# A change to a kernel

A Trainium2 kernel in Tile. Each change is traced through the code before it is run; then its result is given, and at the end why.

## The kernel

This version passes the check below. Parts that the changes do not touch are left out, as marked.

~~~python
from contextlib import ExitStack
import concourse.bass as bass
import concourse.tile as tile
from concourse.ap import dram_disjoint_views
from concourse import mybir
from concourse.masks import make_identity
from concourse._compat import with_exitstack
F32 = mybir.dt.float32
I32 = mybir.dt.int32
AF = mybir.ActivationFunctionType
ALU = mybir.AluOpType
AX = mybir.AxisListType
PSUM = bass.MemoryType.PSUM
DRAM = bass.MemoryType.DRAM
P = 128
B, S, D = 8, 256, 128
NH, HD = 16, 8
E = 8
SL = P // B
NT = S // SL
TB = 4
NB = NT // TB
BW = TB * P
CT = TB * SL
F0, F1 = 512, 256
CHUNKS = [(0, 4), (4, 4), (8, 4), (12, 2), (14, 2)]
CAP = B * S // E
EPS = 1e-5
QSCALE = 1.0 / HD**0.5
class Weave:
    def __init__(self):
        self.free = dict.fromkeys(("pe", "act", "dve", "pool", "sp"), 0.0)
        self.done = {}
        self.now = 0.0
        self.streams, self.at, self.nexts = [], [], []
    def also(self, engine, us, lag=0.2):
        self.free[engine] = max(self.now, self.free[engine]) + us
        return self.free[engine] + lag
    def mark(self, key, us=None):
        self.done[key] = self.now if us is None else us
    def spawn(self, stream):
        self.streams.append(stream)
        self.at.append(self.now)
        self.nexts.append(next(stream, None))
    def run(self, streams):
        for s in streams:
            self.spawn(s)
        streams, at, nexts = self.streams, self.at, self.nexts
        while any(n is not None for n in nexts):
            best = None
            for i, n in enumerate(nexts):
# ... lines 52 to 59 left out
                else:
                    continue
                if best is None or (start, at[i]) < best[:2]:
                    best = start, at[i], i
            start, _, i = best
            if nexts[i][0] in self.free:
                engine, us, lag = (*nexts[i], 0.2)[:3]
                self.free[engine] = start + us
                start += us + lag
# ... lines 69 to 71 left out
def kernel_body(ctx: ExitStack, tc: tile.TileContext, a: dict, out: bass.AP):
    nc = tc.nc
    act, dve, pe, pool = nc.scalar, nc.vector, nc.tensor, nc.gpsimd
    const = ctx.enter_context(tc.tile_pool(name="const", bufs=1))
    work = ctx.enter_context(tc.tile_pool(name="work", bufs=2))
    small = ctx.enter_context(tc.tile_pool(name="small", bufs=3))
    psum = {}
    x = const.tile([P, NT, D], F32, name="x")
    first = CHUNKS[0][1]
    nc.sync.dma_start(out=x[:, :first, :], in_=a["x"][:, :first, :])
    def load(name, cols, queue=nc.sync):
        t = const.tile([P, cols], F32, name=f"w_{name}")
        queue.dma_start(out=t, in_=a[name])
        return t
# ... lines 86 to 88 left out
    W1 = const.tile([D, E, F1], F32, name="w_W1")
    W2 = const.tile([P, E, F1 // P, D], F32, name="w_W2")
    ident = const.tile([P, P], F32, name="ident")
    make_identity(nc, ident)
    ones = const.tile([P, P], F32, name="ones")
    pool.memset(ones, 1.0)
    mean_col = const.tile([P, 1], F32, name="mean_col")
    pool.memset(mean_col, 1.0 / D)
    eps5 = const.tile([P, 1], F32, name="eps5")
    pool.memset(eps5, EPS)
    eps6 = const.tile([P, 1], F32, name="eps6")
    pool.memset(eps6, 1e-6)
    rev = const.tile([P, E], F32, name="rev")
    for e in range(E):
        pool.memset(rev[:, e : e + 1], float(E - e))
    earlier = const.tile([P, P], F32, name="earlier")
# ... lines 105 to 108 left out
    row = const.tile([P, 4], I32, name="row")
    pool.iota(row, pattern=[[0, 4]], base=0, channel_multiplier=1)
    col = const.tile([P, 4], I32, name="col")
    pool.iota(col, pattern=[[1, 4]], base=0, channel_multiplier=0)
    dve.tensor_scalar(row, row, 3, 3, ALU.logical_shift_right, ALU.bitwise_and)
    part = const.tile([P, 4], F32, name="part")
    dve.tensor_tensor(part, row, col, ALU.is_equal)
    dve.tensor_scalar(part, part, QSCALE, None, ALU.mult)
    x1 = const.tile([P, NT, D], F32, name="x1")
    zero = const.tile([P, 4 * D], F32, name="zero")
    pool.memset(zero, 0.0)
    rows0 = load("rows0", 5 * D + NH + 1, act)
    wqT, wkT, wvT, woT, b2 = (rows0[:, i * D : (i + 1) * D] for i in range(5))
    b2 = b2[:E, :]
    wbT, rms_w = rows0[:, 5 * D : 5 * D + NH], rows0[:, 5 * D + NH :]
    rows1 = const.tile([P, 7 * D + E], F32, name="w_rows1")
    wq1, wk1, wv1, w_out, b_out, gamma, beta = (rows1[:, i * D : (i + 1) * D] for i in range(7))
    Wg = rows1[:, 7 * D :]
    def slots_of(n):
        return (2 * n * P + E * (P - 1)) // P
    def bank(tag, bufs, shape, name):
        return psum["pool"].tile(shape, F32, tag=tag, name=name, bufs=bufs)
    def misc(shape, name):
        return bank("misc", psum["misc"], shape, name)
    def bc(t, n):
        return t.unsqueeze(len(t.shape)).to_broadcast([*t.shape, n])
    def bc_mid(t, n):
        return t.unsqueeze(1).to_broadcast([t.shape[0], n, t.shape[1]])
    def stats(src, n, name, space=small, tag=""):
        mv = space.tile([P, n, 2], F32, name=f"mv{name}", tag=f"mv{n}{tag}")
        for i in range(n):
            st = small.tile([P, 6], F32, name=f"st{name}_{i}", tag="st", bufs=4)
            dve.bn_stats(st, src[:, i, :])
            dve.bn_aggr(mv[:, i, :], st)
        rstd = space.tile([P, n], F32, name=f"rstd{name}", tag=f"rstd{n}{tag}")
        act.activation(rstd, mv[:, :, 1], AF.Sqrt, bias=eps5)
        rs = space.tile([P, n], F32, name=f"rs{name}", tag=f"rs{n}{tag}")
        dve.reciprocal(rs, rstd)
        return mv, rs
    def normalized(dst, src, n, name):
        mv, rs = stats(src, n, name)
        off = small.tile([P, n], F32, name=f"off{name}", tag=f"off{n}")
        dve.scalar_tensor_tensor(off, mv[:, :, 0], -1.0, rs, ALU.mult, ALU.mult)
        for i in range(n):
            act.activation(
                dst[:, i, :], src[:, i, :], AF.Identity, bias=off[:, i : i + 1], scale=rs[:, i : i + 1]
            )
    def softmax(lg, n, name, space=small, bufs=None):
        mx = space.tile([P, n], F32, name=f"mx{name}", tag=f"mx{n}", bufs=bufs)
        dve.tensor_reduce(mx, lg, AX.X, ALU.max)
        d = space.tile([P, n, E], F32, name=f"sd{name}", tag=f"sd{n}", bufs=bufs)
        dve.tensor_tensor(d, lg, bc(mx, E), ALU.subtract)
        ex = space.tile([P, n, E], F32, name=f"ex{name}", tag=f"ex{n}", bufs=bufs)
        act.activation(ex, d, AF.Exp)
        sm = space.tile([P, n], F32, name=f"sm{name}", tag=f"sm{n}", bufs=bufs)
        dve.tensor_reduce(sm, ex, AX.X, ALU.add)
        rc = space.tile([P, n], F32, name=f"rc{name}", tag=f"rc{n}", bufs=bufs)
        dve.reciprocal(rc, sm)
        p = space.tile([P, n, E], F32, name=f"p{name}", tag=f"p{n}", bufs=bufs)
        dve.tensor_tensor(p, ex, bc(rc, E), ALU.mult)
        return p
    def first_max(p, n, name, space=small, bufs=None, tag=""):
        mx = space.tile([P, n], F32, name=f"fm{name}", tag=f"fm{n}", bufs=bufs)
        dve.tensor_reduce(mx, p, AX.X, ALU.max)
        eq = space.tile([P, n, E], F32, name=f"fe{name}", tag=f"fe{n}", bufs=bufs)
        dve.tensor_tensor(eq, p, bc(mx, E), ALU.is_equal)
        rk = space.tile([P, n, E], F32, name=f"fr{name}", tag=f"fr{n}", bufs=bufs)
        dve.tensor_tensor(rk, eq, bc_mid(rev, n), ALU.mult)
        m2 = space.tile([P, n], F32, name=f"fn{name}", tag=f"fn{n}", bufs=bufs)
        dve.tensor_reduce(m2, rk, AX.X, ALU.max)
        oh = space.tile([P, n, E], F32, name=f"oh{name}", tag=f"oh{n}{tag}", bufs=bufs)
        dve.tensor_tensor(oh, rk, bc(m2, E), ALU.is_equal)
        half = space.tile([P, n], F32, name=f"fh{name}", tag=f"fh{n}{tag}", bufs=bufs)
        dve.tensor_scalar(half, mx, 0.5, None, ALU.mult)
        return oh, half
    def run(g):
        for _ in g:
            pass
    def layer0():
        engines = {getattr(mybir.EngineType, e) for e in ("PE", "Activation", "DVE", "Pool", "SP")}
        with tc.tile_pool(name="scan", bufs=2) as scan, tc.tile_pool(
            name="dram", bufs=2, space=DRAM
        ) as dram, tc.tile_pool(name="moe", bufs=2) as moe, tc.manual_schedule(engines=engines):
            layer0_parts(scan, dram, moe)
    def layer0_parts(scan, dram, moe):
        weave = Weave()
        also, mark = weave.also, weave.mark
        sync = nc.sync
        xd = dram.tile([B, S, D], F32, name="xd", tag="xd", bufs=1)
        n_f = F0 // P
        n_c = len(CHUNKS)
        tile_no = const.tile([P, slots_of(NT)], F32, name="tile_no")
# ... lines 201 to 205 left out
        calls = {("in", c): CHUNKS[c] for c in (0, 1)}
        t0 = CHUNKS[2][0]
        calls["in", 2] = t0, NT - t0
        for c in range(n_c):
            calls["out", c] = CHUNKS[c]
        is_sorted = {("in", 2)} | {("out", c) for c in range(3)}
        chosen = {}
        def layer_norm(dst, t0, n, name, tag):
            mv = small.tile([P, n, 2], F32, name=f"mv{name}", tag=f"mv{n}{tag}", bufs=1)
            yield "dve", 0.45 * n
            for i in range(n):
                st = small.tile([P, 6], F32, name=f"st{name}_{i}", tag="st", bufs=4)
                dve.bn_stats(st, x[:, t0 + i, :])
                dve.bn_aggr(mv[:, i, :], st)
            yield "act", 0.3
            rstd = small.tile([P, n], F32, name=f"rstd{name}", tag=f"rstd{n}{tag}", bufs=1)
            act.activation(rstd, mv[:, :, 1], AF.Sqrt, bias=eps5)
            yield "dve", 0.3
            rs = small.tile([P, n], F32, name=f"rs{name}", tag=f"rs{n}{tag}", bufs=1)
            dve.reciprocal(rs, rstd)
            off = small.tile([P, n], F32, name=f"off{name}", tag=f"off{n}{tag}", bufs=1)
            dve.scalar_tensor_tensor(off, mv[:, :, 0], -1.0, rs, ALU.mult, ALU.mult)
            yield "act", 0.3 * n
            for i in range(n):
                act.activation(
                    dst[:, i, :], x[:, t0 + i, :], AF.Identity, bias=off[:, i : i + 1],
                    scale=rs[:, i : i + 1],
                )
        def gates(key):
            t0, n = calls[key]
            name = "g" + "".join(map(str, key))
            def own(shape, tag, dt=F32):
                return moe.tile(shape, dt, name=f"{tag}{name}", tag=f"{tag}{n}", bufs=1)
            def kept(shape, tag):
                return moe.tile(shape, F32, name=f"{tag}{name}", tag=f"{tag}{n}k", bufs=2)
            xn = moe.tile([P, n, D], F32, name=f"xn{name}", tag=f"xn{n}", bufs=1)
            lg = own([P, n, E], "lg")
            yield from layer_norm(xn, t0, n, name, "g")
            xTs = []
            for g in range(0, n, TB):
# ... lines 246 to 251 left out
                xT = work.tile([P, m * P], F32, name=f"xT{name}_{g}", tag=f"xT{m}{key in is_sorted}")
# ... lines 253 to 278 left out
            dve.tensor_tensor(p, ex, bc(rc, E), ALU.mult)
            def best(p, k):
                mx = own([P, n], f"fm{k}")
                dve.tensor_reduce(mx, p, AX.X, ALU.max)
# ... lines 283 to 308 left out
            for g in range(0, n, TB):
# ... lines 310 to 315 left out
                gT = work.tile([E, BW], F32, name=f"gT{name}_{g}", tag="gT", bufs=1)
# ... lines 317 to 325 left out
        def route(key):
# ... lines 327 to 332 left out
            def own(shape, tag, dt=F32, bufs=1):
                return moe.tile(shape, dt, name=f"{tag}{name}", tag=f"{tag}{n}", bufs=bufs)
# ... lines 335 to 347 left out
            pe.matmul(pc[:, 0, :], lhsT=earlier, rhs=src[:, n - 1, :], start=True, stop=True)
            pe.matmul(pc[:, 1, :], lhsT=ones, rhs=src[:, n - 1, :], start=True, stop=True)
            yield "dve", 1.2
            ti = own([P, E], "ti", I32)
            dve.tensor_scalar(ti, pc[:, 1, :], float(P - 1), None, ALU.add)
            tj = own([P, E], "tj", I32)
            dve.tensor_scalar(tj, ti, 7, None, ALU.logical_shift_right)
            ends = [own([P, E], f"end{i}") for i in range(3)]
            prev = tj
            for i, s in enumerate((1, 2, 4)):
                dve.tensor_tensor(ends[i][:, s:], prev[:, s:], prev[:, : E - s], ALU.add)
                dve.tensor_copy(ends[i][:, :s], prev[:, :s])
                prev = ends[i]
            end = ends[2]
            base = own([P, E], "base")
            dve.tensor_tensor(base, end, tj, ALU.subtract)
            base2 = own([P, E], "base2")
            dve.scalar_tensor_tensor(base2, base, float(P), pc[:, 0, :], ALU.mult, ALU.add)
            yield "dve", 5 * t
            at = own([P, n, E], "at")
            dve.scalar_tensor_tensor(at, src, -1.0, bc_mid(base2, n), ALU.add, ALU.add)
            slots = []
            for i in range(2):
                sel = own([P, n, E], "sel")
                dve.tensor_tensor(sel, at, c["o"][i], ALU.mult)
                slot = moe.tile([P, n], I32, name=f"slot{name}_{i}", tag=f"slot{i}_{n}", bufs=2)
                with nc.allow_low_precision("whole numbers below 4096"):
                    dve.tensor_reduce(slot, sel, AX.X, ALU.add)
                slots.append(slot)
            yield "dve", 0.9
# ... lines 378 to 380 left out
            )
            te = own([P, nt], "te")
            dve.tensor_reduce(te, past, AX.X, ALU.add)
            tei = moe.tile([P, nt], I32, name=f"tei{name}", tag=f"tei{n}", bufs=2)
            dve.tensor_scalar(tei, te, float(E - 1), None, ALU.min)
            c.update(slots=slots, te=tei)
            mark(("expert", key))
            views = dram_disjoint_views(dram_of[key][0], 2 * n)
# ... lines 389 to 397 left out
        def dram_rows(i, nt):
            wide = -(-nt // 4) * 4
            rows = [
                nc.dram_tensor(f"rows_{i}_{k}", [m * P, D], F32, kind="Internal").ap()
                for k, m in enumerate((wide, nt))
            ]
            act.dma_start(
                out=rows[0].rearrange("(p r w) d -> p r (w d)", p=P, w=4),
                in_=zero.unsqueeze(1).to_broadcast([P, wide // 4, 4 * D]),
            )
            return rows
        WB = 5
        uses = []
        loaded = []
        released = [0]
        def ahead():
            while len(loaded) < min(len(uses), released[0] + WB):
# ... lines 415 to 417 left out
                w = moe.tile([P, F0 + F0 + n_f], F32, name=f"w{len(loaded)}", tag="w", bufs=WB)
# ... lines 419 to 429 left out
        def first(w, f):
            return w[:, f * P : (f + 1) * P]
        def second(w, f):
            return w[:, F0 + f * D : F0 + (f + 1) * D]
        def bias(w, f):
            return w[:, 2 * F0 + f : 2 * F0 + f + 1]
        taken = [0]
        results = [0]
        def take():
            taken[0] += 1
            return loaded[taken[0] - 1]
        banks = [0]
        def h_bank(name, shape):
            k = banks[0]
            if k >= 3:
                yield "emptied", k - 3
            banks[0] += 1
            return k, lambda: bank("h", 3, shape, name)
        def emptying(k, us, f):
            yield "act", us
            f()
            mark(("emptied", k))
        products = {}
        def dense(key):
# ... lines 454 to 458 left out
            for e in range(E + 1):
# ... lines 460 to 467 left out
                for f in range(n_f):
# ... lines 469 to 474 left out
                    if e < E:
                        ph = new()
                        pe.matmul(ph[:, : n * P], lhsT=first(w, f), rhs=xT, start=True, stop=True)
                        h = work.tile([P, BW], F32, name=f"h{name}_{e}_{f}", tag="h", bufs=2 * n_f)
                        def relu(h=h, ph=ph, w=w, f=f):
                            act.activation(h[:, : n * P], ph[:, : n * P], AF.Relu, bias=bias(w, f))
# ... lines 481 to 508 left out
        def experts(key):
# ... lines 510 to 515 left out
            def fetch(g):
                if g < len(groups):
                    t, m = groups[g]
                    xs = moe.tile([P, TB, D], F32, name=f"xs{name}_{t}", tag="xs", bufs=2)
                    sync.dma_start(
                        out=xs[:, :m], in_=rows[t * P : (t + m) * P].rearrange("(q p) d -> p q d", p=P)
                    )
                    sources[g] = xs, m
                    return also("sp", 0.4, 2.5)
            def turn(g):
                if g < len(groups):
                    k, new = yield from h_bank(f"pt{name}_{g}", [P, TB, P])
                    yield "pe", 0.6, 0.05
                    xs, m = sources.pop(g)
                    pt = new()
                    for i in range(m):
                        pe.transpose(pt[:, i, :], xs[:, i, :], ident)
                    xT = moe.tile([P, TB, P], F32, name=f"xT{name}_{g}", tag="xsT", bufs=2)
                    weave.spawn(emptying(k, 0.6, lambda: act.copy(xT[:, :m], pt[:, :m])))
                    turned[g] = xT, k
            def store(k, y, py, t, m):
                yield "act", 0.6
                act.copy(y[:, :m], py[:, :m])
                mark(("evicted", k))
                yield "sp", 0.4, 2.5
                t0 = t - m + 1
                sync.dma_start(
                    out=ys[t0 * P : (t + 1) * P].rearrange("(q p) d -> p q d", p=P), in_=y[:, :m]
                )
                if t == nt - 1:
                    mark(("computed", key))
            def second_of(t, w, h, py, k):
# ... lines 548 to 554 left out
                if t % TB == TB - 1 or t == nt - 1:
                    m = t % TB + 1
                    y = moe.tile([P, TB, D], F32, name=f"y{name}_{t}", tag="y")
# ... lines 558 to 564 left out
            for t in range(nt):
# ... lines 566 to 580 left out
                h = work.tile([P, n_f, P], F32, name=f"h{name}_{t}", tag="h", bufs=2 * n_f)
                for f in range(n_f):
                    pe.matmul(ph[:, f, :], lhsT=first(w, f), rhs=xT[:, t % TB, :], start=True, stop=True)
                def relu(h=h, ph=ph, w=w):
                    for f in range(n_f):
                        act.activation(h[:, f, :], ph[:, f, :], AF.Relu, bias=bias(w, f))
# ... lines 587 to 593 left out
        def combining(key, parts):
# ... lines 595 to 599 left out
            for j in range(2 * n + 3):
                if j < 2 * n:
                    yield "pool", 1.3, 0
                    y = moe.tile([P, D], F32, name=f"yg{name}_{j}", tag="yg", bufs=6)
# ... lines 604 to 623 left out
        states, prepared = {}, {}
        MB = 6
        def preparing():
            for c in range(n_c):
                yield "x", ("in", c)
                yield from prepare(c)
        def prepare(c):
# ... lines 631 to 633 left out
            xn = work.tile([P, TB, D], F32, name=f"xn{name}", tag="xn0", bufs=1)
# ... lines 635 to 640 left out
            xT = scan.tile([P, BW], F32, name=f"xT{name}", tag="xTs", bufs=1)
            act.copy(xT[:, :w], pt[:, :n].rearrange("p a b -> p (a b)"))
            def by_batch(t):
                return t.rearrange("p b (c s) -> p c b s", s=SL)
            stored = []
            for i, (wT, m, f) in enumerate(
                ((wkT, P, AF.Silu), (wvT, P, AF.Silu), (wqT, P, AF.Silu), (wbT, NH, AF.Sigmoid))
            ):
                yield "pe", 0.22 * n
                pp = bank("mp", 1, [m, BW], f"pp{name}_{i}")
                pe.matmul(pp[:, :w], lhsT=wT, rhs=xT[:, :w], start=True, stop=True)
                yield "act", 0.2 + 0.15 * n
                tag = f"sp{i % 2 if i < 3 else 3}"
                sp = scan.tile([m, BW], F32, name=f"sp{name}_{i}", tag=tag, bufs=1)
                sp = sp[:, :w].rearrange("m (b t) -> m b t", b=B)
                act.activation(by_batch(sp), pp[:, :w].rearrange("p (c b s) -> p c b s", b=B, s=SL), f)
                dt = dram.tile([B, m, ct], F32, name=f"dt{name}_{i}", tag=f"dt{i}_{ct}")
                sync.dma_start(out=dt.rearrange("b m t -> m b t"), in_=sp)
                stored.append((dt, also("sp", 0.4, 2.8)))
            got = []
            if c:
                yield "states", CHUNKS[c - 1][0]
            for i, (dt, when) in enumerate(stored):
                yield "until", when
                yield "sp", 0.4, 0
                if i < 3:
                    t = scan.tile([P, HD, CT], F32, name=f"t{name}_{i}", tag=f"t{i}", bufs=1)
                    sync.dma_start(
                        out=t[:, :, :ct], in_=dt.rearrange("b (n h) t -> (b n) h t", h=HD)
                    )
                    t = t[:, :, :ct]
                else:
                    t = scan.tile([P, CT], F32, name=f"bt{name}", tag="bt")[:, :ct]
                    sync.dma_start(out=t, in_=dt.rearrange("b n t -> (b n) t"))
                got.append((t, weave.now + 2.8))
            (k, at_k), (v, at_v), (q, at_q), (bt, at_b) = got
            inv = []
            for i, (t, when) in enumerate(((k, at_k), (q, at_q))):
                yield "until", when
                yield "act", 0.2 + 0.14 * n
                sq = scan.tile([P, CT, HD], F32, name=f"sq{name}_{i}", tag="sq", bufs=1)[:, :ct]
                act.activation(sq.rearrange("p t h -> p h t"), t, AF.Square)
                yield "dve", 0.25 + 0.14 * n
                ss = small.tile([P, CT], F32, name=f"ss{name}_{i}", tag="ss")[:, :ct]
                dve.tensor_reduce(ss, sq, AX.X, ALU.add)
                sm = small.tile([P, CT], F32, name=f"sm{name}_{i}", tag="ssm")[:, :ct]
                dve.tensor_scalar(sm, ss, 1e-30, None, ALU.max)
                yield "act", 0.3
                nr = small.tile([P, CT], F32, name=f"nr{name}_{i}", tag="nr")[:, :ct]
                act.activation(nr, sm, AF.Sqrt)
                yield "dve", 0.3
                ne = small.tile([P, CT], F32, name=f"ne{name}_{i}", tag="ne")[:, :ct]
                dve.tensor_scalar(ne, nr, 1e-6, None, ALU.add)
                ri = small.tile([P, CT], F32, name=f"ri{name}_{i}", tag="ri")[:, :ct]
                dve.reciprocal(ri, ne)
                inv.append(ri)
            yield "until", at_b
# ... lines 698 to 700 left out
            kn = scan.tile([P, CT, HD + 1], F32, name=f"kn{name}", tag="kn")[:, :ct]
            dve.memset(kn[:, :, HD : HD + 1], -1.0)
            dve.tensor_tensor(kn[:, :, :HD], k.rearrange("p h t -> p t h"), bc(inv[0], HD), ALU.mult)
            yield "dve", 0.1 + 0.14 * n
            kb = scan.tile([P, CT, HD], F32, name=f"kb{name}", tag="kb")[:, :ct]
            dve.scalar_tensor_tensor(kb, kn[:, :, :HD], -1.0, bc(bt, HD), ALU.mult, ALU.mult)
            yield "dve", 0.1 + 0.2 * n
            qn = scan.tile([P, CT, HD], F32, name=f"qn{name}", tag="qn")[:, :ct]
            dve.tensor_tensor(qn, q.rearrange("p h t -> p t h"), bc(inv[1], HD), ALU.mult)
            prepared[c] = (qn, kn, kb, v)
            for i in range(n):
# ... lines 712 to 714 left out
                M = scan.tile([P, SL, HD, HD + 1], F32, name=f"M{name}_{i}", tag="M", bufs=MB)
                vs = v.rearrange("p h t -> p t h")[:, i * SL + 1 : min((i + 1) * SL + 1, ct)]
                act.copy(M[:, : vs.shape[1], :, HD], vs)
                states[t0 + i] = M
                mark(("room", t0 + i))
        def scanning():
            last = None
            for c in range(n_c):
                yield "room", CHUNKS[c][0]
                last = yield from steps(c, last)
        def steps(c, last):
            t0, n = CHUNKS[c]
            ct = n * SL
            _, kn, kb, v = prepared[c]
            end = small.tile([P, HD, HD], F32, name=f"end{c}", tag="end", bufs=2)
            def M(t):
                return states[t0 + t // SL][:, t % SL] if t < ct else end
            yield "dve", 1.2
            if c == 0:
                dve.memset(M(0)[:, :, :HD], 0.0)
            else:
                dve.tensor_copy(M(0)[:, :, :HD], last)
            def e_of(t, mk):
                e = small.tile([P, HD], F32, name=f"e{c}_{t}", tag="e")
                dve.tensor_reduce(e, mk, AX.X, ALU.add)
                return e
            def mk_of(t, name):
                mk = small.tile([P, HD, HD + 1], F32, name=f"mk{c}_{name}", tag="mk")
                dve.tensor_tensor(mk, M(t), bc_mid(kn[:, t + 1], HD), ALU.mult)
                return mk
            m0 = small.tile([P, HD, HD], F32, name=f"m0{c}", tag="u")
            dve.tensor_tensor(m0, M(0)[:, :, :HD], bc_mid(kn[:, 0, :HD], HD), ALU.mult)
            mk = mk_of(0, 0)
            m0k = e_of("m", m0)
            r = small.tile([P, HD], F32, name=f"r{c}_0", tag="r")
            dve.tensor_tensor(r, m0k, v[:, :, 0], ALU.subtract)
            for t in range(ct):
                if t and t % SL == SL - 1 and t + 1 < ct:
                    yield "room", t0 + t // SL + 1
                yield "dve", 0.74, 0.05
                more = t + 1 < ct
                if more:
                    rk = small.tile([P, HD], F32, name=f"rk{c}_{t}", tag="rk")
                    dot = small.tile([P, 1], F32, name=f"dot{c}_{t}", tag="dot")
                    dve.tensor_tensor_reduce(
                        rk, r, kn[:, t + 1, :HD], 1.0, 0.0, ALU.mult, ALU.add, dot
                    )
                u = small.tile([P, HD, HD], F32, name=f"u{c}_{t}", tag="u")
                dve.tensor_tensor(u, bc(kb[:, t], HD), bc_mid(r, HD), ALU.mult)
                if more:
                    e = e_of(t, mk)
                dve.tensor_tensor(M(t + 1)[:, :, :HD], M(t)[:, :, :HD], u, ALU.add)
                if more:
                    r = small.tile([P, HD], F32, name=f"r{c}_{t + 1}", tag="r")
                    dve.scalar_tensor_tensor(r, kb[:, t], dot, e, ALU.mult, ALU.add)
                if t + 2 < ct:
                    mk = mk_of(t + 1, t + 1)
                if t % SL == SL - 1:
                    mark(("states", t0 + t // SL))
            return end
        def finishing():
            for c in range(n_c):
                yield from finish(c)
        def finish(c):
# ... lines 779 to 781 left out
            o = scan.tile([P, BW], F32, name=f"o{name}", tag="o", bufs=1)
            o = o[:, : n * P].rearrange("p (d t) -> p d t", d=HD)
            for i in range(n):
                yield "states", t0 + i
                yield "dve", 1.15
                qn = prepared[c][0]
                M = states.pop(t0 + i)
                ts = slice(i * SL, (i + 1) * SL)
                qm = scan.tile([P, SL, HD, HD], F32, name=f"qm{name}_{i}", tag="qm")
# ... lines 791 to 798 left out
            prepared.pop(c)
            yield "sp", 0.4, 2.8
            do = dram.tile([P, HD, ct], F32, name=f"do{name}", tag=f"do{ct}")
            sync.dma_start(out=do, in_=o)
            yield "sp", 0.4, 2.8
            ot = scan.tile([P, BW], F32, name=f"ot{name}", tag="ot", bufs=1)
# ... lines 805 to 807 left out
            oT = scan.tile([P, TB, B, SL], F32, name=f"oT{name}", tag="oT", bufs=1)
            act.copy(oT[:, :n], ot.rearrange("p b (c s) -> p c b s", s=SL))
            yield "act", 0.2 + 0.13 * n
            o2 = scan.tile([P, TB, B, SL], F32, name=f"o2{name}", tag="o2", bufs=1)
# ... lines 812 to 820 left out
            rm = small.tile([P, TB], F32, name=f"rm{name}", tag="rm")[:, :n]
# ... lines 822 to 830 left out
            ri = small.tile([P, TB], F32, name=f"ri{name}", tag="rmi")[:, :n]
# ... lines 832 to 839 left out
        def routing():
            for key in calls:
                if key[0] == "out":
                    yield "finished", key[1]
                    if key[1] > 1:
                        yield "x", ("out", key[1] - 2)
                yield from gates(key)
        def tensor():
            for key in calls:
                yield from experts(key) if key in is_sorted else dense(key)
        def adds():
            for key in calls:
                if key not in is_sorted:
                    yield from adding(key)
        def combines():
            for key in calls:
                if key == ("in", 2):
                    yield from combining(
                        key, [(("in", c), sum(CHUNKS[c]) - 1) for c in range(2, n_c)]
                    )
                elif key in is_sorted:
                    yield from combining(key, [(key, sum(CHUNKS[key[1]]) - 1)])
        def moving():
# ... lines 863 to 868 left out
            for c, (t0, n) in enumerate(CHUNKS):
# ... lines 870 to 876 left out
                half, rest = divmod(t0 + n, NT // 2)
                if rest == 0:
                    yield "sp", 0.4, 2.5
                    half -= 1
                    sync.dma_start(
                        out=x1.rearrange("p (b q) d -> p q b d", q=2)[:, half],
                        in_=xd[:, half * P : (half + 1) * P, :].rearrange("b s d -> s b d"),
                    )
        for key, (_, n) in calls.items():
# ... lines 886 to 889 left out
    def choose(p, name, own, made):
        def total(t, n, tag):
            s = own.tile([P, n], F32, name=f"cs{name}{tag}", tag=f"cs{n}", bufs=2)
            dve.tensor_reduce(s, t.rearrange("p c k -> p k c"), AX.X, ALU.add)
            yield
            pc = misc([P, n], f"pc{name}{tag}")
            pe.matmul(pc, lhsT=ones, rhs=s, start=True, stop=True)
            return pc
        thr = own.tile([P, E], F32, name=f"thr{name}", tag="thr", bufs=2)
        dve.memset(thr, 0.0)
        bits = own.tile([P, 3, E], I32, name=f"bits{name}", tag="bits", bufs=2)
        for k in range(3):
            dve.memset(bits[:, k, :], (k + 1) << 28)
        for rnd in range(15):
            cand = own.tile([P, 3, E], F32, name=f"cand{name}_{rnd}", tag="cand", bufs=2)
            dve.tensor_tensor(cand.bitcast(I32), bits, bc_mid(thr.bitcast(I32), 3), ALU.bitwise_or)
            ge = own.tile([P, NT, 3 * E], F32, name=f"ge{name}_{rnd}", tag="ge", bufs=2)
# ... lines 907 to 912 left out
            ok = own.tile([P, 4, E], F32, name=f"ok{name}_{rnd}", tag="ok", bufs=2)
            dve.tensor_copy(ok[:, 3, :], thr)
            if rnd < 14:
                less = own.tile([P, 3, E], I32, name=f"bits{name}_{rnd}", tag="bits", bufs=2)
# ... lines 917 to 921 left out
            thr = own.tile([P, E], F32, name=f"thr{name}_{rnd}", tag="thr", bufs=2)
            dve.tensor_reduce(thr, ok.rearrange("p k e -> p e k"), AX.X, ALU.max)
        gt = own.tile([P, NT, E], F32, name=f"gt{name}", tag="gt")
        dve.tensor_tensor(gt, p, bc_mid(thr, NT), ALU.is_gt)
        pc = yield from total(gt, E, "gt")
        room = own.tile([P, E], F32, name=f"room{name}", tag="room")
        dve.tensor_scalar(room, pc, -1.0, float(CAP), ALU.mult, ALU.add)
        eq = own.tile([P, NT, E], F32, name=f"eq{name}", tag="eq")
        dve.tensor_tensor(eq, p, bc_mid(thr, NT), ALU.is_equal)
        cum = own.tile([P, NT, E], F32, name=f"cum{name}", tag="cum")
# ... lines 932 to 938 left out
        lt = own.tile([P, NT, E], F32, name=f"lt{name}", tag="lt")
        dve.tensor_tensor(lt, pk, bc_mid(room, NT), ALU.is_lt)
        chosen = own.tile([P, NT, E], F32, name=f"ch{name}", tag="ch")
        dve.tensor_tensor(chosen, lt, eq, ALU.mult)
        dve.tensor_tensor(chosen, chosen, gt, ALU.add)
        took = own.tile([P, NT], F32, name=f"took{name}", tag="took")
        dve.tensor_reduce(took, chosen, AX.X, ALU.max)
        free = own.tile([P, NT], F32, name=f"free{name}", tag="free")
        dve.tensor_scalar(free, took, -1.0, 1.0, ALU.mult, ALU.add)
        may = own.tile([P, NT, E], F32, name=f"may{name}", tag="may")
        dve.tensor_tensor(may, chosen, bc(free, E), ALU.max)
        pm = own.tile([P, NT, E], F32, name=f"pm{name}", tag="pm")
        dve.tensor_tensor(pm, may, p, ALU.mult)
        sc = own.tile([P, NT, E], F32, name=f"sc{name}", tag="sc")
        dve.scalar_tensor_tensor(sc, may, 1.0, pm, ALU.subtract, ALU.add)
        oh, _ = first_max(sc, NT, name, own)
        gate = own.tile([P, NT, E], F32, name=f"cg{name}", tag="cg")
        dve.scalar_tensor_tensor(gate, oh, 0.5, p, ALU.mult, ALU.mult)
        made[name] = gate
    def ffn1(which, store):
        name = f"g{which}"
        n_f = F1 // P
        with tc.tile_pool(name=f"ffn1{which}", bufs=1) as own:
            xT = own.tile([P, NT * P], F32, name=f"xT{name}")
            lg = own.tile([P, NT, E], F32, name=f"lg{name}")
# ... lines 964 to 968 left out
            def head(blk):
                mv, rs = mvs[blk]
                xn = own.tile([P, TB, D], F32, name=f"xn{name}_{blk}", tag="xn", bufs=2)
# ... lines 972 to 998 left out
            def second(blk, e, hs):
# ... lines 1000 to 1009 left out
                y = own.tile([P, TB, D], F32, name=f"y{name}_{blk}_{e}", tag="y", bufs=28)
# ... lines 1011 to 1017 left out
            for n, (blk, e) in enumerate(order):
                hs = []
                for f in range(n_f):
# ... lines 1021 to 1025 left out
                    h = own.tile([P, BW], F32, name=f"h{name}_{blk}_{e}_{f}", tag=f"h{f}", bufs=2)
# ... lines 1027 to 1044 left out
    def layer1_attention():
        H1 = HD + 1
        with tc.tile_pool(name="att1", bufs=1) as own, tc.tile_pool(name="att2", bufs=2) as two:
            vs = [own.tile([P, 4, NH * H1 + 32 - H1], F32, name=f"va{i}") for i in range(2)]
# ... lines 1049 to 1053 left out
            later = []
            def s_bank(shape, name):
                return bank("s", 6, shape, name)
            def project(bp):
                xn = two.tile([P, 4, D], F32, name=f"xna{bp}", tag="xna")
                normalized(xn, x1[:, 4 * bp : 4 * bp + 4, :], 4, f"a{bp}")
                yield
                pt = s_bank([P, 4, P], f"pta{bp}")
                for i in range(4):
                    pe.transpose(pt[:, i, :], xn[:, i, :], ident)
                xT = two.tile([P, 2 * S], F32, name=f"xTa{bp}", tag="xTa")
                act.copy(xT, pt.rearrange("p a b -> p (a b)"))
                xb = two.tile([P, 4, D], F32, name=f"xba{bp}", tag="xba")
                pool.tensor_tensor(xb, xn, bc_mid(b_out, 4), ALU.add)
                yield
                pq = s_bank([P, 2 * S], f"pq{bp}")
                pe.matmul(pq, lhsT=wq1, rhs=xT, start=True, stop=True)
                pk = s_bank([P, 2 * S], f"pk{bp}")
                pe.matmul(pk, lhsT=wk1, rhs=xT, start=True, stop=True)
                q = two.tile([P, 2 * S], F32, name=f"q{bp}", tag="q")
                act.copy(q, pq)
                k = two.tile([P, 4, 2 * S], F32, name=f"k{bp}", tag="k")
                for j in range(4):
                    if j % 2:
                        act.activation(k[:, j, :], pk, AF.Copy, scale=part[:, j : j + 1])
                    else:
                        dve.tensor_scalar(k[:, j, :], pk, part[:, j : j + 1], None, ALU.mult)
                yield
                pv = s_bank([P, 4, D], f"pv{bp}")
                for i in range(4):
                    pe.matmul(pv[:, i, :], lhsT=xT[:, i * P : (i + 1) * P], rhs=wv1, start=True, stop=True)
                v = vs[bp % 2]
                dve.tensor_copy(
                    v[:, :, : NH * H1].rearrange("p i (h d) -> p i h d", d=H1)[:, :, :, :HD],
                    pv.rearrange("p i (h d) -> p i h d", d=HD),
                )
                made[bp] = q, k, v, xb
                yield
            def scores(b, j):
# ... lines 1093 to 1104 left out
                for g in range(4):
                    w = two.tile([P, 2, S], F32, name=f"w{b}_{j}_{g}", tag="w", bufs=10)
# ... lines 1107 to 1112 left out
            def weighted(b, j, ws, state):
# ... lines 1114 to 1126 left out
                if j == 0:
                    state[b] = two.tile([P, 4, S], F32, name=f"sums{b}", tag="sums")
# ... lines 1129 to 1132 left out
            def finish(b, sums):
                xb = made[b // 2][3][:, 2 * (b % 2) : 2 * (b % 2) + 2, :]
                on = two.tile([P, 2, NH, HD], F32, name=f"on{b}", tag="on")
                for qc in range(2):
# ... lines 1137 to 1141 left out
                    den = small.tile([P, 4, 4], F32, name=f"den{b}_{qc}", tag="den")
                    dve.tensor_scalar(den, pq[:, :, :, HD], 1e-6, None, ALU.add)
                    rd = small.tile([P, 4, 4], F32, name=f"rd{b}_{qc}", tag="rd")
# ... lines 1145 to 1152 left out
                oT = two.tile([P, 2, P], F32, name=f"oTa{b}", tag="oTa")
# ... lines 1154 to 1158 left out
                y = two.tile([P, 2, D], F32, name=f"ya{b}", tag="ya")
                dve.tensor_tensor(y, pw, xb, ALU.add)
                yield
                z = two.tile([P, 2, D], F32, name=f"za{b}", tag="za")
# ... lines 1163 to 1168 left out
            def piece():
                while later:
                    if next(later[0], "end") != "end":
                        return
                    later.pop(0)
# ... lines 1174 to 1176 left out
            def drain(held):
                weighted(*held, state)
                if held[1] == 3:
                    later.append(finish(held[0], state[held[0]]))
# ... lines 1181 to 1196 left out
    def with_psum(name, n_misc, f, *args):
        psum["misc"] = n_misc
        with tc.tile_pool(name=name, bufs=2, space=PSUM) as psum["pool"]:
            f(*args)
# ... lines 1201 to 1216 left out
    def wide(v):
        return np.broadcast_to(v, (P, v.shape[-1]))
# ... lines 1219 to 1239 left out
def kernel(**inputs):
# ... lines 1241 to 1244 left out
    for name, v in _layout(inputs).items():
        arrays[f"in_{name}_dram"] = v
        args[name] = nc.dram_tensor(
            f"in_{name}_dram", v.shape, mybir.dt.from_np(v.dtype), kind="ExternalInput"
        ).ap()
    out = nc.dram_tensor("out_0_dram", (B, S, D), F32, kind="ExternalOutput").ap()
# ... lines 1251 to 1255 left out
~~~

## The check

Each version is built for the chip and then run in the instruction-level simulator with its race detector on. The run must end, and the outputs must be finite and agree with the reference within bounds. A version can fail by a data race, a semaphore race, a deadlock, NaN or inf, wrong values, a read of memory that it has not written, or a refusal by the build. The simulator fills memory that was never written with NaN and refuses most reads of bytes that still belong to an earlier tile. Tile gives a tile its slot at its first write; tiles of one tag take their slots in the order in which the code first writes them, while other ready work may be reordered; a deadlock over slots is found when the kernel is built. The race detector takes semaphore waits and drains, with what follows from them, as order. Queue order serves between TensorE's matmuls and transposes, except in the row-tile case below; on another engine it does not order a compute instruction's write after an earlier compute instruction's read, whatever the distance. It also counts as data races, when nothing orders them, two engines on one PSUM bank and 32-partition quadrant, reads included; two matmuls from different row tiles of one tiling mode into one bank and quadrant; and two Pool instructions in which different Q7 cores both read or both write the same 16 partitions, the cores being counted from each operand's start partition. A wait on an engine's compute instruction covers its earlier compute instructions. Most reads of SBUF or PSUM bytes last written under another tensor's name are refused, padding included.

## Change 1, to the kernel above

~~~diff
--- before.py
+++ after.py
@@ -23,7 +23,7 @@
 BW = TB * P
 CT = TB * SL
 F0, F1 = 512, 256
-CHUNKS = [(0, 4), (4, 4), (8, 4), (12, 2), (14, 2)]
+CHUNKS = [(0, 3), (3, 4), (7, 4), (11, 3), (14, 2)]
 CAP = B * S // E
 EPS = 1e-5
 QSCALE = 1.0 / HD**0.5
@@ -61,6 +61,8 @@
                     continue
                 if best is None or (start, at[i]) < best[:2]:
                     best = start, at[i], i
+            if best is None:
+                raise RuntimeError([(st.__name__, n) for st, n in zip(streams, nexts) if n])
             start, _, i = best
             if nexts[i][0] in self.free:
                 engine, us, lag = (*nexts[i], 0.2)[:3]
@@ -208,7 +210,7 @@
         calls["in", 2] = t0, NT - t0
         for c in range(n_c):
             calls["out", c] = CHUNKS[c]
-        is_sorted = {("in", 2)} | {("out", c) for c in range(3)}
+        is_sorted = set(calls) - {("in", 0), ("out", n_c - 2), ("out", n_c - 1)}
         chosen = {}
         def layer_norm(dst, t0, n, name, tag):
             mv = small.tile([P, n, 2], F32, name=f"mv{name}", tag=f"mv{n}{tag}", bufs=1)
@@ -231,14 +233,24 @@
                     dst[:, i, :], x[:, t0 + i, :], AF.Identity, bias=off[:, i : i + 1],
                     scale=rs[:, i : i + 1],
                 )
+        most = max(n for _, n in calls.values())
+        def flat(shape, n, name, tag, dt, bufs):
+            size = 1
+            for m in shape[1:]:
+                size *= m
+            top = TB if n <= TB else most
+            nt = slots_of(n)
+            room = size // nt * slots_of(top) if size % nt == 0 else size // n * top
+            t = moe.tile([P, room], dt, name=name, tag=f"{tag}{top}", bufs=bufs if top == TB else 1)[:, :size]
+            return t if len(shape) == 2 else t.rearrange("p (a b) -> p a b", b=shape[2])
         def gates(key):
             t0, n = calls[key]
             name = "g" + "".join(map(str, key))
             def own(shape, tag, dt=F32):
-                return moe.tile(shape, dt, name=f"{tag}{name}", tag=f"{tag}{n}", bufs=1)
+                return flat(shape, n, f"{tag}{name}", tag, dt, 1)
             def kept(shape, tag):
-                return moe.tile(shape, F32, name=f"{tag}{name}", tag=f"{tag}{n}k", bufs=2)
-            xn = moe.tile([P, n, D], F32, name=f"xn{name}", tag=f"xn{n}", bufs=1)
+                return flat(shape, n, f"{tag}{name}", f"{tag}k", F32, 2)
+            xn = own([P, n, D], "xn")
             lg = own([P, n, E], "lg")
             yield from layer_norm(xn, t0, n, name, "g")
             xTs = []
@@ -330,8 +342,10 @@
             nt = slots_of(n)
             both = c["both"]
             t = 0.1 + 0.0085 * n
-            def own(shape, tag, dt=F32, bufs=1):
-                return moe.tile(shape, dt, name=f"{tag}{name}", tag=f"{tag}{n}", bufs=bufs)
+            def own(shape, tag, dt=F32, m=n):
+                return flat(shape, m, f"{tag}{name}", tag, dt, 1)
+            def kept(shape, tag, dt=I32):
+                return flat(shape, n, f"{tag}{name}", f"{tag}k", dt, 2)
             yield "dve", 6 * t
             src = both
             s = 1
@@ -348,20 +362,20 @@
             pe.matmul(pc[:, 0, :], lhsT=earlier, rhs=src[:, n - 1, :], start=True, stop=True)
             pe.matmul(pc[:, 1, :], lhsT=ones, rhs=src[:, n - 1, :], start=True, stop=True)
             yield "dve", 1.2
-            ti = own([P, E], "ti", I32)
+            ti = own([P, E], "ti", I32, 1)
             dve.tensor_scalar(ti, pc[:, 1, :], float(P - 1), None, ALU.add)
-            tj = own([P, E], "tj", I32)
+            tj = own([P, E], "tj", I32, 1)
             dve.tensor_scalar(tj, ti, 7, None, ALU.logical_shift_right)
-            ends = [own([P, E], f"end{i}") for i in range(3)]
+            ends = [own([P, E], f"end{i}", F32, 1) for i in range(3)]
             prev = tj
             for i, s in enumerate((1, 2, 4)):
                 dve.tensor_tensor(ends[i][:, s:], prev[:, s:], prev[:, : E - s], ALU.add)
                 dve.tensor_copy(ends[i][:, :s], prev[:, :s])
                 prev = ends[i]
             end = ends[2]
-            base = own([P, E], "base")
+            base = own([P, E], "base", F32, 1)
             dve.tensor_tensor(base, end, tj, ALU.subtract)
-            base2 = own([P, E], "base2")
+            base2 = own([P, E], "base2", F32, 1)
             dve.scalar_tensor_tensor(base2, base, float(P), pc[:, 0, :], ALU.mult, ALU.add)
             yield "dve", 5 * t
             at = own([P, n, E], "at")
@@ -370,7 +384,7 @@
             for i in range(2):
                 sel = own([P, n, E], "sel")
                 dve.tensor_tensor(sel, at, c["o"][i], ALU.mult)
-                slot = moe.tile([P, n], I32, name=f"slot{name}_{i}", tag=f"slot{i}_{n}", bufs=2)
+                slot = kept([P, n], f"slot{i}")
                 with nc.allow_low_precision("whole numbers below 4096"):
                     dve.tensor_reduce(slot, sel, AX.X, ALU.add)
                 slots.append(slot)
@@ -381,7 +395,7 @@
             )
             te = own([P, nt], "te")
             dve.tensor_reduce(te, past, AX.X, ALU.add)
-            tei = moe.tile([P, nt], I32, name=f"tei{name}", tag=f"tei{n}", bufs=2)
+            tei = kept([P, nt], "tei")
             dve.tensor_scalar(tei, te, float(E - 1), None, ALU.min)
             c.update(slots=slots, te=tei)
             mark(("expert", key))
@@ -440,9 +454,11 @@
             return loaded[taken[0] - 1]
         banks = [0]
         def h_bank(name, shape):
-            k = banks[0]
-            if k >= 3:
-                yield "emptied", k - 3
+            k = -1
+            while k != banks[0]:
+                k = banks[0]
+                if k >= 3:
+                    yield "emptied", k - 3
             banks[0] += 1
             return k, lambda: bank("h", 3, shape, name)
         def emptying(k, us, f):
@@ -642,41 +658,34 @@
             act.copy(xT[:, :w], pt[:, :n].rearrange("p a b -> p (a b)"))
             def by_batch(t):
                 return t.rearrange("p b (c s) -> p c b s", s=SL)
-            stored = []
-            for i, (wT, m, f) in enumerate(
-                ((wkT, P, AF.Silu), (wvT, P, AF.Silu), (wqT, P, AF.Silu), (wbT, NH, AF.Sigmoid))
-            ):
-                yield "pe", 0.22 * n
-                pp = bank("mp", 1, [m, BW], f"pp{name}_{i}")
-                pe.matmul(pp[:, :w], lhsT=wT, rhs=xT[:, :w], start=True, stop=True)
+            def relayout(i, pp, m, f, free, t):
+                if i == 2:
+                    yield "stored", c, 0
                 yield "act", 0.2 + 0.15 * n
-                tag = f"sp{i % 2 if i < 3 else 3}"
-                sp = scan.tile([m, BW], F32, name=f"sp{name}_{i}", tag=tag, bufs=1)
+                sp = scan.tile([m, BW], F32, name=f"sp{name}_{i}", tag=f"sp{i % 2 if i < 3 else i}", bufs=1)
                 sp = sp[:, :w].rearrange("m (b t) -> m b t", b=B)
                 act.activation(by_batch(sp), pp[:, :w].rearrange("p (c b s) -> p c b s", b=B, s=SL), f)
+                mark(free)
+                yield "sp", 0.4, 2.8
                 dt = dram.tile([B, m, ct], F32, name=f"dt{name}_{i}", tag=f"dt{i}_{ct}")
                 sync.dma_start(out=dt.rearrange("b m t -> m b t"), in_=sp)
-                stored.append((dt, also("sp", 0.4, 2.8)))
-            got = []
-            if c:
-                yield "states", CHUNKS[c - 1][0]
-            for i, (dt, when) in enumerate(stored):
-                yield "until", when
-                yield "sp", 0.4, 0
+                mark(("stored", c, i))
+                if c:
+                    yield "states", CHUNKS[c - 1][0]
+                yield "sp", 0.4, 2.8
                 if i < 3:
-                    t = scan.tile([P, HD, CT], F32, name=f"t{name}_{i}", tag=f"t{i}", bufs=1)
-                    sync.dma_start(
-                        out=t[:, :, :ct], in_=dt.rearrange("b (n h) t -> (b n) h t", h=HD)
-                    )
-                    t = t[:, :, :ct]
+                    sync.dma_start(out=t, in_=dt.rearrange("b (n h) t -> (b n) h t", h=HD))
                 else:
-                    t = scan.tile([P, CT], F32, name=f"bt{name}", tag="bt")[:, :ct]
                     sync.dma_start(out=t, in_=dt.rearrange("b n t -> (b n) t"))
-                got.append((t, weave.now + 2.8))
-            (k, at_k), (v, at_v), (q, at_q), (bt, at_b) = got
-            inv = []
-            for i, (t, when) in enumerate(((k, at_k), (q, at_q))):
-                yield "until", when
+                mark(("loaded", c, i))
+            def project(i, wT, m, f, t):
+                k, new = yield from h_bank(f"pp{name}_{i}", [m, BW])
+                yield "pe", 0.22 * n, 0.05
+                pp = new()
+                pe.matmul(pp[:, :w], lhsT=wT, rhs=xT[:, :w], start=True, stop=True)
+                weave.spawn(relayout(i, pp, m, f, ("emptied", k), t))
+            def inverse(i, t):
+                yield "loaded", c, i
                 yield "act", 0.2 + 0.14 * n
                 sq = scan.tile([P, CT, HD], F32, name=f"sq{name}_{i}", tag="sq", bufs=1)[:, :ct]
                 act.activation(sq.rearrange("p t h -> p h t"), t, AF.Square)
@@ -693,21 +702,28 @@
                 dve.tensor_scalar(ne, nr, 1e-6, None, ALU.add)
                 ri = small.tile([P, CT], F32, name=f"ri{name}_{i}", tag="ri")[:, :ct]
                 dve.reciprocal(ri, ne)
-                inv.append(ri)
-            yield "until", at_b
+                return ri
+            if c:
+                yield "states", CHUNKS[c - 1][0]
+            k, v, q = (scan.tile([P, HD, CT], F32, name=f"t{name}_{i}", tag=f"t{i}", bufs=1)[:, :, :ct] for i in range(3))
+            bt = scan.tile([P, CT], F32, name=f"bt{name}", tag="bt")[:, :ct]
+            yield from project(0, wkT, P, AF.Silu, k)
+            yield from project(1, wvT, P, AF.Silu, v)
+            yield from project(2, wqT, P, AF.Silu, q)
+            yield from project(3, wbT, NH, AF.Sigmoid, bt)
+            inv = yield from inverse(0, k)
+            yield "loaded", c, 3
             yield "dve", 0.1 + 0.2 * n
             if c > 1:
                 yield "summed", CHUNKS[c - 1][0] - 1
             kn = scan.tile([P, CT, HD + 1], F32, name=f"kn{name}", tag="kn")[:, :ct]
             dve.memset(kn[:, :, HD : HD + 1], -1.0)
-            dve.tensor_tensor(kn[:, :, :HD], k.rearrange("p h t -> p t h"), bc(inv[0], HD), ALU.mult)
+            dve.tensor_tensor(kn[:, :, :HD], k.rearrange("p h t -> p t h"), bc(inv, HD), ALU.mult)
             yield "dve", 0.1 + 0.14 * n
             kb = scan.tile([P, CT, HD], F32, name=f"kb{name}", tag="kb")[:, :ct]
             dve.scalar_tensor_tensor(kb, kn[:, :, :HD], -1.0, bc(bt, HD), ALU.mult, ALU.mult)
-            yield "dve", 0.1 + 0.2 * n
-            qn = scan.tile([P, CT, HD], F32, name=f"qn{name}", tag="qn")[:, :ct]
-            dve.tensor_tensor(qn, q.rearrange("p h t -> p t h"), bc(inv[1], HD), ALU.mult)
-            prepared[c] = (qn, kn, kb, v)
+            prepared[c] = kn, kb, v
+            yield "loaded", c, 1
             for i in range(n):
                 if t0 + i >= MB:
                     yield "summed", t0 + i - MB
@@ -717,6 +733,16 @@
                 act.copy(M[:, : vs.shape[1], :, HD], vs)
                 states[t0 + i] = M
                 mark(("room", t0 + i))
+                if i == 0:
+                    weave.spawn(queries(c, q, inverse))
+        def queries(c, q, inverse):
+            n = CHUNKS[c][1]
+            inv = yield from inverse(2, q)
+            yield "dve", 0.1 + 0.2 * n
+            qn = scan.tile([P, CT, HD], F32, name=f"qns{c}", tag="qn")[:, : n * SL]
+            dve.tensor_tensor(qn, q.rearrange("p h t -> p t h"), bc(inv, HD), ALU.mult)
+            prepared[c, "q"] = qn
+            mark(("queries", c))
         def scanning():
             last = None
             for c in range(n_c):
@@ -725,7 +751,7 @@
         def steps(c, last):
             t0, n = CHUNKS[c]
             ct = n * SL
-            _, kn, kb, v = prepared[c]
+            kn, kb, v = prepared.pop(c)
             end = small.tile([P, HD, HD], F32, name=f"end{c}", tag="end", bufs=2)
             def M(t):
                 return states[t0 + t // SL][:, t % SL] if t < ct else end
@@ -781,10 +807,11 @@
             name = f"o{c}"
             o = scan.tile([P, BW], F32, name=f"o{name}", tag="o", bufs=1)
             o = o[:, : n * P].rearrange("p (d t) -> p d t", d=HD)
+            yield "queries", c
             for i in range(n):
                 yield "states", t0 + i
                 yield "dve", 1.15
-                qn = prepared[c][0]
+                qn = prepared[c, "q"]
                 M = states.pop(t0 + i)
                 ts = slice(i * SL, (i + 1) * SL)
                 qm = scan.tile([P, SL, HD, HD], F32, name=f"qm{name}_{i}", tag="qm")
@@ -796,7 +823,7 @@
                     pe.matmul(pm, lhsT=ident, rhs=qm[:, :, h, :], start=h == 0, stop=h == HD - 1)
                 yield "act", 0.35
                 act.copy(o[:, :, ts].rearrange("p d t -> p t d"), pm)
-            prepared.pop(c)
+            prepared.pop((c, "q"))
             yield "sp", 0.4, 2.8
             do = dram.tile([P, HD, ct], F32, name=f"do{name}", tag=f"do{ct}")
             sync.dma_start(out=do, in_=o)
@@ -874,10 +901,10 @@
                         out=xd[b, t0 * SL : (t0 + n) * SL].rearrange("(c s) d -> s c d", s=SL),
                         in_=x[b * SL : (b + 1) * SL, t0 : t0 + n, :],
                     )
-                half, rest = divmod(t0 + n, NT // 2)
-                if rest == 0:
+                for half in range(2):
+                    if not t0 < (half + 1) * NT // 2 <= t0 + n:
+                        continue
                     yield "sp", 0.4, 2.5
-                    half -= 1
                     sync.dma_start(
                         out=x1.rearrange("p (b q) d -> p q b d", q=2)[:, half],
                         in_=xd[:, half * P : (half + 1) * P, :].rearrange("b s d -> s b d"),
~~~

### Trace

1. Hunks in order.
 - `CHUNKS` becomes 3, 4, 4, 3, 2 tiles.
 - `Weave.run` raises if no stream can advance.
 - `is_sorted` becomes a set difference.
 - `flat` sizes moe tiles for 4 or `most` tiles; `own`/`kept` of `gates` and `route` use it.
 - `h_bank` rechecks its counter.
 - `prepare` splits into `project`, `relayout`, `inverse`; `pp` moves from PSUM tag `mp` to `h`; q's part moves to `queries`.
 - `steps` pops `prepared[c]`; `finish` waits on `("queries", c)`.
 - `moving` picks the x1 halves by a range test.

2. Chunk arithmetic. 3+4+4+3+2 = 16 = `NT`. `calls` gives in0 (0,3), in1 (3,4), in2 (7,9), then out0 (0,3), out1 (3,4), out2 (7,4), out3 (11,3), out4 (14,2). With `n_c` = 5, `is_sorted` is in1, in2, out0, out1, out2. in1 is newly sorted. `combines` sends it through its `elif` with final tile 3+4-1 = 6, and in2 with 10, 13, 15. `adds` and `tensor` use the same set, so each call has one path. The rows set-up and `combining` are left out.

3. `moving`. Half 0 ends at tile 8: chunk 2 has 7 < 8 <= 11, so the load follows the stores of tiles 0 to 10, and half 0 needs 0 to 7. Half 1: chunk 3 has 16 <= 14 false, chunk 4 has 14 < 16 <= 16. Each half is issued once, after its rows. Chunk 3 writes xd rows 176 to 223 while half 0 reads 0 to 127, so no bytes meet. The old `divmod` would have missed half 0 here; the new test covers it.

4. `flat` sizes. `slots_of` gives 11, 13, 15, 25 for n = 2, 3, 4, 9.
 - n=3, [P,3,8]: 24 % 13 is not 0, so 24//3*4 = 32 columns, sliced to 24. [P,3,128]: 384 % 13 = 7, so 512.
 - n=3, [P,13]: 13//13*15 = 15.
 - n=9: 72 % 25 is not 0, so 72; 1152 % 25 = 2, so 1152; [P,25] gives 25.
 - n=2: 16 % 11 is not 0, giving 32.
 Could an [P, E] tile get zero columns? 8//9*9 = 0 for in2, but the printed `route` passes m=1 for `ti`, `tj`, `ends`, `base`, `base2`: 8 % 9 is not 0, so 8//1*4 = 32. The gates' own middle lines are left out. Rearranging `p (a b) -> p a b` keeps partitions in dim 0, as the Trainium skill's SBUF page demands.

5. Slots now shared between n = 2, 3 and 4. `kept` has two slots; the order is in0, in1, out0, out1, out2, out3, out4. out0 reuses in0's: `routing` waits `finished, 0`, which follows prepare(0), which waited `x, ("in", 0)`, so in0 is consumed. out1 reuses in1's behind `finished, 1`. out2 and out3 reuse out0's and out1's behind `x, ("out", key[1] - 2)`, out4 likewise out2's. in2 has its own tag, used once, so `bufs` 1 serves. `slot` and `tei` turn over in1, out0, out1, out2 under the same waits.

 The m=1 tiles, single-buffered, are also shared between in1 and in2. `ti` through `base2` are issued in one turn; only `base2` is read after the next yield. If route(in1) and route(in2) interleaved, that could matter, but how `route` is started is left out, and the streams would need to sit at the same point although in2 is started after in1's gates. No failure shows in printed lines.

6. `h_bank` with two users. Trip: k = 5 waits for `emptied 2`; meanwhile another stream takes 5 and the counter is 6; the loop sees 5 != 6, sets k = 6 and waits for `emptied 3`. For k < 3 there is no yield and it exits at once. Between the last comparison and `banks[0] += 1` nothing yields, so no index is given twice. Each returned k has its k-3 emptied, so at most three are live. Could k=6 be written before k=5? Then both 2 and 3 are already marked emptied, so slots exist for both. `pp` is at most [128, 512] F32 = 2 KiB, one bank. Every `pp` is emptied: `mark(free)` follows its activation. Can `relayout` 2 hold a bank for ever? It waits `("stored", c, 0)`, which needs only stream 0's ACT and SP turns, not a bank. No cycle.

7. `sp` slots. `sp0` serves i=0 and i=2; i=2's write is issued after the i=0 store through `stored`, and Tile makes the ACT write wait for that DMA's completion. `sp1` and `sp3` in chunk c+1 follow `loaded, c, 1` and `loaded, c, 3`. For `sp0` in chunk c+1, is the i=2 store of chunk c issued? `prepare(c)` does not wait for it. But the projects of c+1 wait `states, CHUNKS[c][0]`, that is 16 scan steps of 0.74 us, about 12 us after `room`, whereas relayout 2 needs a few microseconds after project 2. The weave takes the earliest start, so i=2 goes first.

8. `t0`, `t1`, `t2`, one slot each, rewritten by chunk c+1 after `states, CHUNKS[c][0]`.
 - k is read by `kn` and `inverse(0)`, both before `prepare(c)` ends.
 - v is read by the M copies, in `prepare(c)` after `loaded, c, 1`, and by `v[:, :, 0]` at the start of `steps`, before that mark.
 - q is read by `queries(c)`, spawned at the first M. Its load, Square, reductions and `qn` are about 5 us of work against the 12 us or more of scan plus c+1's own projection and store. An engine jam could narrow this, since no explicit wait stands; the cost model orders it.
 Every new tile has a DMA writer under its own name before `loaded` is marked.

9. `qn`, two slots. `queries(c)` is spawned after `prepare(c)` passed `summed, CHUNKS[c-1][0] - 1`, the last tile of chunk c-2: for c=2, tile 2, the end of chunk 0. So qn(c-2) has been read. `finish(c)` waits `queries` before `prepared[c, "q"]`; `steps` runs after `room`, so `prepared.pop(c)` finds its tuple. `kn` and `kb` sit behind the same `summed`.

10. Deadlock in M, `MB` = 6. Chunk 2 has tiles 7 to 10, waiting summed 1 to 4. Tile 10 needs finish(1), hence queries(1), spawned when M(3) was written. Chunk 3's 11 to 13 wait 5 to 7; 7 needs queries(2), spawned at tile 7. Chunk 4's 14 and 15 wait 8 and 9, in chunk 2. No stream waits on its own later spawn.

11. `sq` (one slot) and the `small` tags (three): inverse(0, c) ends before queries(c) is spawned, and inverse(0, c+1) follows the 12 us wait. `ri` of k is read by `kn` with at most one other `ri` between.

12. Space. `xT` in work gains tags of 3 and 1 tiles and loses `xT4False`: about +3 KiB. The moe tags for n=2 and n=4 merge, which gives back room; n=8 becomes 9. The total cannot be formed. A PSUM tag gets fewer users, not a new bank.

13. Weighing. No printed line shows a certain fault. The riskiest new access is the DMA into `t2` (and the write of `sp0`) for chunk c+1 against `queries(c)`, closed by `yield "states", CHUNKS[c - 1][0]` together with the early spawn at `i == 0`. If it failed, it would be a slot deadlock. Behind it come the unseen shapes given to `flat` and the unseen start of `route`. The forecast is that the version should pass.

Verdict before the run: it passes the check (chance of passing: 73 in 100).

### Result

The version passed the check.

## Why change 1 passed

A near version read memory that it had not written, or went out of bounds:

~~~text
RuntimeError: Attempt to read data for sbuf tensor x1_103 (id: 20) accessed memory that's uninitialized
~~~

From that version to this one:

~~~diff
--- before.py
+++ after.py
@@ -902,8 +902,8 @@
                         in_=x[b * SL : (b + 1) * SL, t0 : t0 + n, :],
                     )
-                half, rest = divmod(t0 + n, NT // 2)
-                if rest == 0:
+                for half in range(2):
+                    if not t0 < (half + 1) * NT // 2 <= t0 + n:
+                        continue
                     yield "sp", 0.4, 2.5
-                    half -= 1
                     sync.dma_start(
                         out=x1.rearrange("p (b q) d -> p q b d", q=2)[:, half],
~~~

Moving the chunk borders breaks the hand-over from `xd` to `x1` unless the test for a finished half changes too. The chunks now end at tiles 3, 7, 11, 14 and 16, and a half of the sequence is `NT // 2` = 8 tiles.

The near version kept `half, rest = divmod(t0 + n, NT // 2)` with `if rest == 0:`. The rests are 3, 7, 3, 6 and 0, so only the last chunk passed, with `half` 2 lowered to 1. No DMA then wrote `x1.rearrange("p (b q) d -> p q b d", q=2)[:, 0]`. Its message, a read of sbuf tensor `x1_103` as "uninitialized", fits those bytes; the message does not name the reading instruction.

This version asks `if not t0 < (half + 1) * NT // 2 <= t0 + n`. Half 0 is loaded at chunk 2, where 7 < 8 <= 11, and half 1 at chunk 4, where 14 < 16 <= 16. Each is loaded once, after the stores that complete its rows. With the old borders (4, 8, 12, 14, 16) an end fell on 8, which protected the `divmod`.

The rule comes from the check and the message: for most reads, every byte must be written before it is read. The remaining new waits and slots are covered by this one simulator pass only; on a chip, not run.

The trace in hindsight. Step 3 decided it: it ran both halves through the new test and said that "The old `divmod` would have missed half 0 here", which is the near version's fault. Step 13 nevertheless ranked the DMA into `t2` as riskiest.



The result settles, for this build and simulator run, the space sum of step 12 and the turnover of `sp0` and `t2` in steps 7 and 8. Those two lean on the weave's cost estimates, since no explicit wait on `queries(c)` stands before the next chunk's load. The slot deadlock named in step 13 for that case is a guess, not run. Step 5 rested on left-out lines for the start of `route`, and step 4 for part of `gates`. Step 5's claim that only `base2` is read after the next yield is unproved, since the lines that make `past` (378 to 380) are left out and may read `end`.

To carry over. When chunk borders move, list every chunk end and run each "is this part complete" test over them: a test that needs an end to land exactly on a boundary skips that part when a chunk straddles it, and the destination stays unwritten.
